# A change to a kernel

A Trainium2 kernel in Tile for eight cores. Each change is traced through the code before it is run; then its result is given, and at the end why.

## The inputs

From the reference program:

~~~python
kernel_name = 'mk_hybrid_d1_jaxref_r8_65cbdb'
~~~

The reference program's inputs, by name, type and shape, before any split over the cores:

~~~text
L0_attn_a_x: bfloat16 [2, 1024, 128]
L0_attn_a_W_qk: bfloat16 [128, 2048]
L0_attn_a_W_out: bfloat16 [1024, 128]
L0_attn_b_W_in: bfloat16 [128, 512]
L0_attn_b_b_in: bfloat16 [512]
L0_attn_b_conv_w: bfloat16 [256, 3]
L0_attn_b_conv_b: bfloat16 [256]
L0_attn_b_W_dt: bfloat16 [256, 64]
L0_attn_b_b_dt: bfloat16 [64]
L0_attn_b_W_B: bfloat16 [256, 64]
L0_attn_b_b_B: bfloat16 [64]
L0_attn_b_W_C: bfloat16 [256, 64]
L0_attn_b_b_C: bfloat16 [64]
L0_attn_b_W_si: bfloat16 [64, 256]
L0_attn_b_b_si: bfloat16 [256]
L0_attn_b_D: bfloat16 [256]
L0_attn_b_W_out: bfloat16 [256, 128]
L0_attn_b_b_out: bfloat16 [128]
L0_ffn_gate_w: bfloat16 [128, 16]
L0_ffn_gate_b: bfloat16 [16]
L0_ffn_shared_wg: bfloat16 [128, 64]
L0_ffn_shared_wu: bfloat16 [128, 64]
L0_ffn_shared_wd: bfloat16 [64, 128]
L0_ffn_experts_wg: bfloat16 [16, 128, 64]
L0_ffn_experts_wu: bfloat16 [16, 128, 64]
L0_ffn_experts_wd: bfloat16 [16, 64, 128]
~~~

## The kernel

This version passes the check below.

~~~python
import contextlib
import concourse.bass as bass
from concourse import mybir
from concourse.expressions import smax
BF = mybir.dt.bfloat16
F32 = mybir.dt.float32
ACT = mybir.ActivationFunctionType
OP = mybir.AluOpType
PSUM = bass.MemoryType.PSUM
ENG = mybir.EngineType
ORDERED = {ENG.PE, ENG.Activation, ENG.DVE, ENG.Pool}
def input_shard_spec():
    return {"L0_attn_a_x": ("core_a", None, None)}
def rsqrt(nc, out, var, half):
    nc.vector.tensor_scalar(out=out, in0=var, scalar1=1e-5, scalar2=None, op0=OP.add)
    nc.gpsimd.tensor_tensor(out=out, in0=out, in1=half, op=OP.pow)
def layer_norm(nc, pool, x, out, half):
    st = pool.tile([128, 2, 6], F32, name="lnst")
    mv = pool.tile([128, 2, 2], F32, name="lnmv")
    rs = pool.tile([128, 2], F32, name="lnrs")
    for t in range(2):
        nc.vector.bn_stats(out=st[:, t, :], in_=x[:, t, :])
        nc.vector.bn_aggr(out=mv[:, t, :], in_=st[:, t, :])
        rsqrt(nc, rs[:, t:t + 1], mv[:, t, 1:2], half[:, 0:1])
    for t in range(2):
        nc.vector.tensor_scalar(out=out[:, t, :], in0=x[:, t, :], scalar1=mv[:, t, 0:1], scalar2=rs[:, t:t + 1], op0=OP.subtract, op1=OP.mult)
def warm_pe(nc, warm, bank, n):
    for k in range(n):
        nc.tensor.matmul(bank, lhsT=warm[:, 0:128], rhs=warm[:], start=True, stop=True)
def kernel(tc, ins, outs):
    nc = tc.nc
    x = ins["L0_attn_a_x"]
    out = outs[0]
    W = {k.replace("L0_attn_a_", "a_").replace("L0_attn_b_", "b_").replace("L0_ffn_", "f_"): (v[:, :, :] if len(v.shape) == 3 else v[:, :] if len(v.shape) == 2 else v[:]) for k, v in ins.items()}
    es = contextlib.ExitStack()
    with es:
        cp = es.enter_context(tc.tile_pool(name="const", bufs=1))
        wk = es.enter_context(tc.tile_pool(name="work", bufs=2))
        js = nc.sync.partition_id() % 4
        xk = cp.tile([128, 8, 128], BF, name="xk")
        xs = x[0].rearrange("(kb p) c -> p kb c", p=128)
        nc.sync.dma_start(out=xk[:, 0:4, :], in_=xs[:, 0:4, :])
        nc.scalar.dma_start(out=xk[:, 4:8, :], in_=xs[:, 4:8, :])
        wqk = cp.tile([128, 2048], BF, name="wqk")
        nc.scalar.dma_start(out=wqk[:, 1024:2048], in_=W["a_W_qk"][:, 1024:2048])
        nc.sync.dma_start(out=wqk[:, 0:1024], in_=W["a_W_qk"][:, 0:1024])
        xo = cp.tile([128, 2, 128], BF, name="xo")
        xv = x[0].rearrange("(i m) c -> i m c", m=128)[:, bass.ds(js * 32, 32), :].rearrange("i (r t) c -> i r (t c)", t=2)
        nc.sync.dma_start(out=xo[:].rearrange("p t c -> p (t c)"), in_=xv)
        def load(name, shape, src):
            t = cp.tile(shape, BF, name=name)
            nc.sync.dma_start(out=t[:], in_=src)
            return t
        wo = load("wo", [128, 8, 128], W["a_W_out"].rearrange("(g r) o -> r g o", r=128))
        win = load("win", [128, 512], W["b_W_in"])
        cwb = cp.tile([128, 256, 3], BF, name="cwb")
        nc.sync.dma_start(out=cwb[:], in_=W["b_conv_w"].rearrange("i k -> (i k)").partition_broadcast(128).rearrange("p (i k) -> p i k", k=3))
        binr = load("binr", [1, 256], W["b_b_in"][0:256].rearrange("(o i) -> o i", o=1))
        convb, bing, binm, Dc, bsi = (load(n, [128, 2], s.rearrange("(h p) -> p h", p=128)) for n, s in (
            ("convb", W["b_conv_b"]), ("bing", W["b_b_in"][256:512]), ("binm", W["b_b_in"][0:256]), ("Dc", W["b_D"]), ("bsi", W["b_b_si"])))
        cw = load("cw", [128, 2, 3], W["b_conv_w"].rearrange("(h p) k -> p h k", p=128))
        bdt = load("bdt", [64, 1], W["b_b_dt"].rearrange("(p o) -> p o", o=1))
        bBr, bCr = (load(n, [1, 64], W["b_b_" + n[1]].rearrange("(o i) -> o i", o=1)) for n in ("bBr", "bCr"))
        wdt, wB, wC = (load("w" + n, [128, 2, 64], W["b_W_" + n].rearrange("(h p) s -> p h s", p=128)) for n in ("dt", "B", "C"))
        wsi = load("wsi", [64, 256], W["b_W_si"])
        wob = load("wob", [128, 2, 128], W["b_W_out"].rearrange("(h p) o -> p h o", p=128))
        bob = load("bob", [128, 128], W["b_b_out"].partition_broadcast(128))
        gw = load("gw", [128, 16], W["f_gate_w"])
        gbias = load("gbias", [128, 16], W["f_gate_b"].partition_broadcast(128))
        swg = load("swg", [128, 64], W["f_shared_wg"])
        swu = load("swu", [128, 64], W["f_shared_wu"])
        swd = load("swd", [64, 128], W["f_shared_wd"])
        ewg = load("ewg", [128, 16, 64], W["f_experts_wg"].rearrange("e d i -> d e i"))
        ewu = load("ewu", [128, 16, 64], W["f_experts_wu"].rearrange("e d i -> d e i"))
        ewd = load("ewd", [128, 8, 128], W["f_experts_wd"].rearrange("(p e) i o -> (e i) p o", e=2))
        hal = cp.tile([128, 8, 16], BF, name="hal")
        allc = cp.tile([64, 8, 16], F32, name="allc")
        every = cp.tile([128, 8, 256], BF, name="every")
        with tc.manual_schedule(engines=ORDERED):
            pid = nc.vector.partition_id()
            jv = pid % 4
            bv = pid // 4
            warm = cp.tile([128, 512], BF, name="warm")
            nc.vector.memset(warm[:], 0.0)
            ident = cp.tile([128, 128], BF, name="ident")
            nc.gpsimd.memset(ident[:], 0.0)
            nc.gpsimd.affine_select(out=ident[:], in_=ident[:], compare_op=OP.not_equal, fill=1.0, base=0, pattern=[[-1, 128]], channel_multiplier=1)
            half = cp.tile([128, 4], F32, name="half")
            nc.gpsimd.memset(half[:], -0.5)
            xn = cp.tile([128, 8, 128], BF, name="xn")
            nc.gpsimd.memset(xn[:, :, 0:1], 1.0)
            cmat = cp.tile([128, 128], BF, name="cmat")
            nc.vector.tensor_copy(out=cmat[:], in_=ident[:])
            nc.vector.memset(cmat[0:1, :], -1.0)
            nc.vector.memset(cmat[0:1, 0:1], 0.0)
            mfull = cp.tile([128, 128], BF, name="mfull")
            nc.gpsimd.memset(mfull[:], 1.0)
            nc.gpsimd.affine_select(out=mfull[:], in_=mfull[:], compare_op=OP.is_ge, fill=0.0, base=0, pattern=[[1, 128]], channel_multiplier=-1)
            mask = cp.tile([128, 2, 2, 16], BF, name="mask")
            def make_mask():
                for k in range(2):
                    nc.vector.tensor_copy(out=mask[:, k, :, :], in_=mfull[:, bass.ds(jv * 32, 32)].rearrange("p (r t) -> p t r", t=2))
            def early_constants():
                nc.gpsimd.memset(sel[:], 0.0)
                sv = sel[:].rearrange("k p (f i) -> k (p f) i", f=2)
                nc.gpsimd.affine_select(out=sv, in_=sv, compare_op=OP.not_equal, fill=1.0, base=0, pattern=[[-1, 16], [0, 64]], channel_multiplier=1)
                nc.gpsimd.tensor_copy(out=identf[:], in_=ident[:])
                prep_steps[0]()
            identf = cp.tile([128, 128], F32, name="identf")
            gwf = cp.tile([128, 16], F32, name="gwf")
            sel = cp.tile([16, 8, 128], BF, name="sel")
            prep = dict(win=win, cwb=cwb, binr=binr, convb=convb, bing=bing, binm=binm, Dc=Dc, bsi=bsi, cw=cw, bdt=bdt, bBr=bBr, bCr=bCr,
                        wdt=wdt, wB=wB, wC=wC, wsi=wsi, wob=wob, bob=bob, ident=ident, half=half, warm=warm)
            x1 = cp.tile([128, 2, 128], F32, name="x1")
            prep_steps = ssm_prep(tc, cp, prep, jv, bv, gw, gwf)
            side = {14 + k: [f] for k, f in enumerate(prep_steps[1:])}
            attention(tc, cp, wk, xk, xn, wqk, wo, ident, cmat, mask, warm, xo, x1, jv, half, make_mask, early_constants, side, identf)
            ffnw = (gwf, gbias, swg, swu, swd, ewg, ewu, ewd, ident, identf, sel, half, warm)
            x2 = cp.tile([128, 2, 128], F32, name="x2")
            x3 = cp.tile([128, 2, 128], F32, name="x3")
            x4 = cp.tile([128, 2, 128], BF, name="x4")
            with tc.collective(replica_groups=[list(range(8))], shared_outs=[hal[:], allc[:], every[:]], sems=3) as cc:
                def gather(k, dst, src):
                    inc = cc.remote_dma_broadcast_einops(dst[:], src, remote_sem=cc.sems[k], repeat="R p f -> S p R f")
                    cc.wait_inc(cc.sems[k], inc, acquire=[dst[:]])
                ffn(tc, wk, x1, x2, ffnw, "f1")
                ssm(tc, wk, x2, x3, prep, lambda s: gather(0, hal, s), lambda s: gather(1, allc, s), hal, allc)
                ffn(tc, wk, x3, x4, ffnw, "f2")
                gather(2, every, x4[:].rearrange("p t c -> p (t c)"))
            ov = out.rearrange("b (i j r t) c -> b j i r (t c)", i=8, j=4, r=16)
            for r in range(8):
                (nc.gpsimd, nc.sync, nc.gpsimd, nc.scalar)[r % 4].dma_start(out=ov[r // 4][r % 4], in_=every[:, r, :])
def attention(tc, cp, wk, xk, xn, wqk, wo, ident, cmat, mask, warm, xo, x1, jv, half, make_mask, early_constants, side, identf):
    nc = tc.nc
    xnT = cp.tile([128, 1024], BF, name="xnT")
    wqT = cp.tile([128, 8, 128], BF, name="wqT")
    wkT = cp.tile([128, 8, 128], BF, name="wkT")
    A = cp.tile([128, 16, 128], BF, name="A")
    Bx = cp.tile([128, 16, 130], BF, name="Bx")
    qA = cp.tile([128, 8, 8, 2, 32], BF, name="qA")
    xq = cp.tile([128, 8, 2, 16], BF, name="xq")
    with tc.tile_pool(name="sp", bufs=4, space=PSUM) as sp, \
            tc.tile_pool(name="up", bufs=2, space=PSUM) as up, \
            tc.tile_pool(name="ptp", bufs=6) as ptp, \
            tc.tile_pool(name="usp", bufs=3) as usp, \
            tc.tile_pool(name="rcp", bufs=4) as rcp:
        def bank(dt=F32):
            return sp.tile([128, 512] if dt == F32 else [128, 1024], dt, name="S")
        copies = {"a": nc.scalar.copy, "v": nc.vector.tensor_copy}
        def wt(dst, off, half, eng):
            wp = bank()
            for k in range(4):
                c = off + (4 * half + k) * 128
                nc.tensor.matmul(wp[:, 128 * k:128 * k + 128], lhsT=wqk[:, c:c + 128], rhs=cmat[:], start=True, stop=True)
            copies[eng](out=dst[:, 4 * half:4 * half + 4, :], in_=wp[:].rearrange("p (a b) -> p a b", b=128))
        def prod(dst, lhs, rhs, g, eng):
            wp = bank()
            for k in range(4):
                h = 8 * (g // 2) + 2 * k + g % 2
                r = slice(64 * (h % 2), 64 * (h % 2) + 64)
                nc.tensor.matmul(wp[:, 128 * k:128 * k + 128], lhsT=lhs[r, h // 2, :], rhs=rhs[r, h // 2, :], start=True, stop=True)
            copies[eng](out=dst[:, 8 * (g // 2) + g % 2:8 * (g // 2) + 8:2, 0:128], in_=wp[:].rearrange("p (a b) -> p a b", b=128))
        def queries(p, eng):
            qp = bank()
            for k in range(2):
                nc.tensor.matmul(qp[:, 256 * k:256 * k + 256], lhsT=A[:, 2 * p + k, :], rhs=xq[:].rearrange("p i t r -> p (i t r)"), start=True, stop=True)
            copies[eng](out=qA[:, p, :, :, :].rearrange("p i h q -> p h i q"), in_=qp[:].rearrange("p (h i q) -> p h i q", h=2, i=8))
        def first_queries():
            for k, eng in ((0, "v"), (1, "a")):
                qp = bank()
                nc.tensor.matmul(qp[:, 0:256], lhsT=A[:, k, :], rhs=xq[:].rearrange("p i t r -> p (i t r)"), start=True, stop=True)
                copies[eng](out=qA[:, 0, :, k, :], in_=qp[:, 0:256].rearrange("p (i q) -> p i q", i=8))
        wps = up.tile([128, 512], F32, name="U")
        def dummies(n):
            for k in range(n):
                nc.tensor.matmul(wps[:], lhsT=warm[:, 0:128], rhs=warm[:], start=True, stop=True)
        dummies(9)
        st = wk.tile([128, 8, 6], F32, name="kst")
        mv = wk.tile([128, 8, 2], F32, name="kmv")
        rs = wk.tile([128, 8], F32, name="krs")
        for hf in range(2):
            g = slice(4 * hf, 4 * hf + 4)
            for k in range(4 * hf, 4 * hf + 4):
                nc.vector.bn_stats(out=st[:, k, :], in_=xk[:, k, :])
            for k in range(4 * hf, 4 * hf + 4):
                nc.vector.bn_aggr(out=mv[:, k, :], in_=st[:, k, :])
            rsqrt(nc, rs[:, g], mv[:, g, 1], half[:])
        def normalize(hf):
            for k in range(4 * hf, 4 * hf + 4):
                nc.vector.tensor_scalar(out=xn[:, k, 1:128], in0=xk[:, k, 1:128], scalar1=mv[:, k, 0:1], scalar2=rs[:, k:k + 1], op0=OP.subtract, op1=OP.mult)
        def trans(hf):
            tp = bank(BF)
            for k in range(4):
                nc.tensor.transpose(out=tp[:, 128 * k:128 * k + 128], in_=xn[:, 4 * hf + k, :], identity=ident[:])
            copies["av"[hf]](out=xnT[:, 512 * hf:512 * hf + 512], in_=tp[:, 0:512])
        wt(wkT, 1024, 0, "a")
        make_mask()
        wt(wqT, 0, 0, "a")
        normalize(0)
        early_constants()
        dummies(2)
        trans(0)
        normalize(1)
        prod(A, wqT, wkT, 0, "a")
        dummies(2)
        trans(1)
        prod(A, wqT, wkT, 1, "a")
        xqs = xnT[:].rearrange("p (i m) -> p i m", m=128)[:, :, bass.ds(jv * 32, 32)].rearrange("p i (r t) -> p i t r", t=2)
        nc.vector.tensor_copy(out=xq[:], in_=xqs)
        dummies(1)
        first_queries()
        nc.gpsimd.memset(Bx[:, :, 128:130], 0.0)
        nc.gpsimd.memset(Bx[0:1, :, 128:129], 1.0)
        blocks = [(p, kbs) for p in range(8) for kbs in ((0,), (7, 1), (6, 2), (5, 3), (4,))]
        S, P, U, UZ = {}, {}, {}, {}
        def score(b, ceil=None):
            p, kbs = blocks[b]
            S[b] = bank()
            o = 0
            for kb in kbs:
                n = 512 - 64 * kb
                nc.tensor.matmul(S[b][:, o:o + n], lhsT=xnT[:, 128 * kb:128 * kb + 128], rhs=qA[:, p, kb:8, :, :].rearrange("p i h q -> p (i h q)"), start=True, stop=True)
                o += n
            P[b] = ptp.tile([128, 512], BF, name="P")
            nc.scalar.activation(out=P[b][:, 0:o], in_=S[b][:, 0:o], func=ACT.Exp, scale=0.125)
            m64 = mask[:].rearrange("p k t r -> p (k t r)")
            if ceil is not None:
                o = 0
                for kb in kbs:
                    nc.vector.tensor_tensor(out=P[b][:, o:o + 64], in0=P[b][:, o:o + 64], in1=ceil[:], op=OP.min)
                    o += 512 - 64 * kb
            elif len(kbs) == 1:
                nc.gpsimd.tensor_tensor(out=P[b][:, 0:64], in0=P[b][:, 0:64], in1=m64, op=OP.mult)
            else:
                n = 512 - 64 * kbs[0]
                d = P[b][:, 0:2 * n].rearrange("p (a c) -> p a c", c=n)[:, :, 0:64]
                nc.gpsimd.tensor_tensor(out=d, in0=d, in1=m64.unsqueeze(1).to_broadcast([128, 2, 64]), op=OP.mult)
        def values(b):
            p, kbs = blocks[b]
            if kbs[0] == 0:
                U[p] = up.tile([128, 512], F32, name="U")
            o = 0
            for kb in kbs:
                n = 512 - 64 * kb
                nc.tensor.matmul(U[p][:, 64 * kb:512], lhsT=xn[:, kb, :], rhs=P[b][:, o:o + n], start=(kb == 0), stop=(kb == 4), skip_group_check=True)
                o += n
            if kbs[0] == 4:
                us = usp.tile([128, 4, 8, 16], BF, name="us")
                nc.vector.tensor_copy(out=us[:].rearrange("p a i r -> p i a r"), in_=U[p][:].rearrange("p (i a r) -> p i a r", i=8, a=4))
                UZ[p] = us
        def project(p, k):
            h = 2 * p + k
            zt = up.tile([128, 2, 129], F32, name="Z")
            for t in range(2):
                nc.tensor.matmul(zt[:, t, :], lhsT=UZ[p][:, 2 * k + t, :, :].rearrange("p i r -> p (i r)"), rhs=Bx[:, h, 0:129], start=True, stop=True)
            rc = rcp.tile([128, 2], F32, name="rc")
            nc.vector.reciprocal(out=rc[:], in_=zt[:, :, 128])
            for t in range(2):
                nc.vector.scalar_tensor_tensor(out=x1[:, t, :], in0=zt[:, t, 0:128], scalar=rc[:, t:t + 1], in1=(xo if h == 0 else x1)[:, t, :], op0=OP.mult, op1=OP.add)
        for b in range(3):
            score(b)
        extra = {0: [lambda: queries(1, "v")], 1: [lambda: prod(Bx, wkT, wo, 0, "v")], 2: [lambda: prod(Bx, wkT, wo, 1, "v")],
                 3: [lambda: wt(wkT, 1024, 1, "a")], 4: [lambda: wt(wqT, 0, 1, "v")], 5: [lambda: queries(2, "v")],
                 7: [lambda: prod(A, wqT, wkT, 2, "a")], 8: [lambda: queries(3, "v")], 9: [lambda: prod(A, wqT, wkT, 3, "a")],
                 11: [lambda: prod(Bx, wkT, wo, 2, "a")], 12: [lambda: prod(Bx, wkT, wo, 3, "v")]}
        for p in range(4, 8):
            extra.setdefault(5 * p - 7, []).append(lambda p=p: queries(p, "v"))
        for b, fs in side.items():
            extra.setdefault(b, []).extend(fs)
        flag = {}
        def norm_products(g):
            if g == 0:
                flag["G"] = bank()
            for h in range(8 * g, 8 * g + 8):
                nc.tensor.matmul(flag["G"][:, 0:128], lhsT=A[:, h, :], rhs=A[:, h, :], start=(h == 0), stop=(h == 15), skip_group_check=True)
        def norm_trace():
            sq = wk.tile([128, 128], F32, name="sq")
            flag["tr"] = wk.tile([128, 1], F32, name="tr")
            nc.vector.scalar_tensor_tensor(out=sq[:], in0=flag["G"][:, 0:128], scalar=1.0, in1=identf[:], op0=OP.mult, op1=OP.mult, accum_out=flag["tr"][:])
        def norm_flag():
            one = bank()
            nc.tensor.matmul(one[0:1, 0:1], lhsT=flag["tr"][:], rhs=onesf[:], start=True, stop=True)
            fi = wk.tile([1, 1], mybir.dt.int32, name="fi")
            nc.vector.tensor_scalar(out=fi[:], in0=one[0:1, 0:1], scalar1=16.0, scalar2=None, op0=OP.is_le)
            flag["fi"] = fi
        def norm_load():
            flag["v"] = nc.values_load(flag["fi"][:], engines=list(ORDERED), min_val=0, max_val=1)
        onesf = wk.tile([128, 1], F32, name="onesf")
        nc.gpsimd.memset(onesf[:], 1.0)
        extra.setdefault(29, []).append(lambda: norm_products(0))
        extra.setdefault(30, []).append(lambda: norm_products(1))
        extra.setdefault(30, []).append(norm_trace)
        extra.setdefault(31, []).append(norm_flag)
        extra.setdefault(34, []).append(norm_load)
        for b in range(len(blocks)):
            for f in extra.get(b, []):
                f()
            if b + 3 < len(blocks):
                score(b + 3)
            values(b)
            if b >= 7 and b % 5 in (2, 3):
                project(b // 5 - 1, b % 5 - 2)
        def next_table():
            nc.scalar.activation(out=warm[0:1, 1:2], in_=P[len(blocks) - 1][0:1, 0:1], func=ACT.Silu)
        next_table()
        for k in range(2):
            project(7, k)
        def subtract_maxima():
            kidx = cp.tile([128, 1024], F32, name="kidx")
            nc.gpsimd.iota(kidx[:], pattern=[[1, 1024]], base=0, channel_multiplier=0, allow_small_or_imprecise_dtypes=True)
            trow = cp.tile([1, 2, 8, 16], F32, name="trow")
            nc.vector.tensor_copy(out=trow[:].rearrange("p t i r -> p i t r"), in_=kidx[0:1, :].rearrange("p (i m) -> p i m", m=128)[:, :, bass.ds(jv * 32, 32)].rearrange("p i (r t) -> p i t r", t=2))
            later = cp.tile([128, 2, 1024], F32, name="later")
            for t in range(2):
                tk = bank()
                nc.tensor.matmul(tk[:, 0:1], lhsT=trow[:, t, :, :].rearrange("p i r -> p (i r)"), rhs=onesf[0:1, :], start=True, stop=True)
                tok = rcp.tile([128, 1], F32, name="tok")
                nc.vector.tensor_scalar(out=tok[:], in0=tk[:, 0:1], scalar1=0.5, scalar2=None, op0=OP.add)
                nc.vector.tensor_scalar(out=later[:, t, :], in0=kidx[:], scalar1=tok[:], scalar2=-1e30, op0=OP.is_gt, op1=OP.mult)
            for p in range(8):
                for k in range(2):
                    for t in range(2):
                        qs = qA[:, p, :, k, 16 * t:16 * t + 16]
                        qc = ptp.tile([128, 8, 16], BF, name="qc")
                        nc.vector.tensor_copy(out=qc[:], in_=qs)
                        ms = ptp.tile([128, 1024], F32, name="ms")
                        for hf in range(2):
                            sb = bank()
                            nc.tensor.matmul(sb[:], lhsT=qc[:].rearrange("p i r -> p (i r)"), rhs=xnT[:, 512 * hf:512 * hf + 512], start=True, stop=True)
                            nc.vector.tensor_tensor(out=ms[:, 512 * hf:512 * hf + 512], in0=sb[:], in1=later[:, t, 512 * hf:512 * hf + 512], op=OP.add)
                        m = rcp.tile([128, 1], F32, name="m")
                        nc.vector.reduce_max(out=m[:], in_=ms[:], axis=mybir.AxisListType.X)
                        mt = bank()
                        nc.tensor.matmul(mt[0:1, 0:128], lhsT=m[:], rhs=identf[:], start=True, stop=True)
                        nc.vector.tensor_scalar(out=qA[0:1, p, :, k, 16 * t:16 * t + 16], in0=mt[0:1, 0:128].rearrange("p (i r) -> p i r", r=16), scalar1=-1.0, scalar2=None, op0=OP.mult)
        with tc.If(flag["v"] < 1):
            subtract_maxima()
            ceil = cp.tile([128, 64], BF, name="ceil")
            nc.vector.tensor_scalar(out=ceil[:], in0=mask[:].rearrange("p k t r -> p (k t r)"), scalar1=3e38, scalar2=None, op0=OP.mult)
            for b in range(len(blocks)):
                score(b, ceil)
                values(b)
                if b % 5 == 4:
                    for k in range(2):
                        project(b // 5, k)
            next_table()
def ffn(tc, wk, xin, xout, weights, name):
    nc = tc.nc
    gwf, gbias, swg, swu, swd, ewg, ewu, ewd, ident, identf, sel, half, warm = weights
    with tc.tile_pool(name=name + "s", bufs=1) as fp, \
            tc.tile_pool(name=name + "w", bufs=4) as fw, \
            tc.tile_pool(name=name + "p", bufs=6, space=PSUM) as ps, \
            tc.tile_pool(name=name + "q", bufs=1, space=PSUM) as ps1:
        def bank():
            return ps.tile([128, 512], F32, name="k")
        yp = ps1.tile([128, 2, 128], F32, name="yp")
        ys = ps1.tile([128, 2, 128], F32, name="ys")
        warm_pe(nc, warm, bank()[:], 9)
        h = fp.tile([128, 2, 128], F32, name="h")
        layer_norm(nc, wk, xin, h, half)
        hT = fp.tile([128, 256], BF, name="hT")
        hTf = fp.tile([128, 256], F32, name="hTf")
        tps = [bank() for t in range(2)]
        for t in range(2):
            nc.tensor.transpose(out=tps[t][:, 0:128], in_=h[:, t, :], identity=identf[:])
        cs = [slice(0, 128), slice(128, 256)]
        nc.vector.tensor_copy(out=hTf[:, cs[0]], in_=tps[0][:, 0:128])
        nc.scalar.copy(out=hT[:, cs[1]], in_=tps[1][:, 0:128])
        nc.vector.tensor_copy(out=hTf[:, cs[1]], in_=tps[1][:, 0:128])
        nc.scalar.copy(out=hT[:, cs[0]], in_=tps[0][:, 0:128])
        rp = bank()
        for t in range(2):
            nc.tensor.matmul(rp[:, 16 * t:16 * t + 16], lhsT=hTf[:, cs[t]], rhs=gwf[:], start=True, stop=True)
        sh = bank()
        nc.tensor.matmul(sh[0:64, 0:256], lhsT=swg[:], rhs=hT[:], start=True, stop=True)
        nc.tensor.matmul(sh[0:64, 256:512], lhsT=swu[:], rhs=hT[:], start=True, stop=True)
        gu = {}
        def up(q):
            gu[q] = (bank(), bank())
            for w, dst in ((ewg, gu[q][0]), (ewu, gu[q][1])):
                for k in range(2):
                    p = 2 * q + k
                    nc.tensor.matmul(dst[:, 256 * k:256 * k + 256], lhsT=w[:, 2 * p:2 * p + 2, :].rearrange("p a b -> p (a b)"), rhs=hT[:], start=True, stop=True)
        sg, ag = {}, {}
        def silu(q):
            sg[q] = fw.tile([128, 512], BF, name="sg")
            nc.scalar.activation(out=sg[q][:], in_=gu[q][0][:], func=ACT.Silu)
        def times_u(q, eng):
            ag[q] = fw.tile([128, 512], BF, name="ag")
            eng.tensor_tensor(out=ag[q][:], in0=sg[q][:], in1=gu[q][1][:], op=OP.mult)
        up(0)
        up(1)
        z = fp.tile([128, 2, 16], F32, name="z")
        nc.vector.tensor_tensor(out=z[:], in0=rp[:, 0:32].rearrange("p (t e) -> p t e", t=2), in1=gbias[:].unsqueeze(1).to_broadcast([128, 2, 16]), op=OP.add)
        th = fp.tile([128, 2, 16], F32, name="th")
        nc.scalar.activation(out=th[:], in_=z[:], func=ACT.Tanh, scale=0.5)
        nc.gpsimd.tensor_scalar(out=th[:], in0=th[:], scalar1=0.5, scalar2=0.5, op0=OP.mult, op1=OP.add)
        sgs = fp.tile([64, 256], BF, name="sgs")
        nc.scalar.activation(out=sgs[:], in_=sh[0:64, 0:256], func=ACT.Silu)
        res = fp.tile([128, 2, 128], F32, name="res")
        nc.gpsimd.tensor_tensor(out=res[:], in0=xin[:], in1=h[:], op=OP.add)
        top = fp.tile([128, 2, 8], F32, name="top")
        rep = fp.tile([128, 2, 16], F32, name="rep")
        for t in range(2):
            nc.vector.max(out=top[:, t, :], in_=z[:, t, :])
        nc.vector.memset(top[:, :, 2:8], -3e38)
        for t in range(2):
            nc.vector.match_replace(out=rep[:, t, :], in_to_replace=top[:, t, :], in_values=z[:, t, :], imm_value=3e38)
        den = fp.tile([128, 2], F32, name="den")
        G = fp.tile([128, 2, 16], BF, name="G")
        for t in range(2):
            nc.vector.scalar_tensor_tensor(out=G[:, t, :], in0=rep[:, t, :], scalar=3e38, in1=th[:, t, :], op0=OP.is_ge, op1=OP.mult, accum_out=den[:, t:t + 1])
        silu(0)
        silu(1)
        gp = ps.tile([128, 1024], BF, name="k")
        for t in range(2):
            nc.tensor.transpose(out=gp[0:16, 128 * t:128 * t + 128], in_=G[:, t, :], identity=ident[:])
        up(2)
        times_u(0, nc.vector)
        GT = fp.tile([16, 256], BF, name="GT")
        nc.vector.tensor_copy(out=GT[:], in_=gp[0:16, 0:256])
        silu(2)
        asd = fp.tile([64, 256], BF, name="asd")
        nc.vector.tensor_tensor(out=asd[:], in0=sgs[:], in1=sh[0:64, 256:512], op=OP.mult)
        bc = {}
        def gate(q):
            bc[q] = bank()
            for k in range(2):
                nc.tensor.matmul(bc[q][:, 256 * k:256 * k + 256], lhsT=sel[:, 2 * q + k, :], rhs=GT[:], start=True, stop=True)
        gate(0)
        up(3)
        times_u(1, nc.vector)
        gate(1)
        for t in range(2):
            nc.tensor.matmul(ys[:, t, :], lhsT=asd[:, cs[t]], rhs=swd[:], start=(t == 0), stop=(t == 1), skip_group_check=True)
        a, gb = {}, {}
        def times_gate(q, eng):
            a[q] = fw.tile([128, 512], BF, name="a")
            eng.tensor_tensor(out=a[q][:], in0=ag[q][:], in1=gb[q][:], op=OP.mult)
        def copy_gate(q):
            gb[q] = fw.tile([128, 512], BF, name="gb")
            nc.scalar.copy(out=gb[q][:], in_=bc[q][:])
        def down(q):
            for k in range(2):
                for t in range(2):
                    nc.tensor.matmul(yp[:, t, :], lhsT=a[q][:, 256 * k + 128 * t:256 * k + 128 * t + 128], rhs=ewd[:, 2 * q + k, :], start=(q == 1 and k == 0 and t == 0), stop=(q == 3 and k == 1), skip_group_check=True)
        copy_gate(0)
        silu(3)
        times_gate(0, nc.gpsimd)
        copy_gate(1)
        times_u(2, nc.vector)
        times_gate(1, nc.vector)
        gate(2)
        copy_gate(2)
        times_u(3, nc.vector)
        down(1)
        gate(3)
        copy_gate(3)
        times_gate(2, nc.vector)
        nc.vector.tensor_scalar(out=den[:], in0=den[:], scalar1=1e-37, scalar2=None, op0=OP.max)
        down(0)
        down(2)
        times_gate(3, nc.vector)
        nc.vector.reciprocal(out=den[:], in_=den[:])
        nc.vector.tensor_tensor(out=res[:], in0=ys[:], in1=res[:], op=OP.add)
        down(3)
        for t in range(2):
            nc.vector.scalar_tensor_tensor(out=xout[:, t, :], in0=yp[:, t, :], scalar=den[:, t:t + 1], in1=res[:, t, :], op0=OP.mult, op1=OP.add)
def ssm_prep(tc, cp, d, jv, bv, gw, gwf):
    nc = tc.nc
    T = lambda shape, dt, name: d.setdefault(name, cp.tile(shape, dt, name=name))
    wtap, btap, fb = T([128, 3, 256], BF, "wtap"), T([1, 3, 256], BF, "btap"), T([128, 12], F32, "fb")
    wBh, bBh, woh = T([128, 2, 64], BF, "wBh"), T([1, 64], BF, "bBh"), T([128, 2, 128], BF, "woh")
    o64, c64, ones = T([64, 64], BF, "o64"), T([64, 64], BF, "c64"), T([1, 256], BF, "ones")
    zc, am, ast = T([64, 33], F32, "zc"), T([64, 8, 32], F32, "am"), T([64, 8, 32], F32, "ast")
    vfull, vhalo, vneg = T([128, 4, 8, 2], BF, "vfull"), T([128, 8, 2], BF, "vhalo"), T([1, 8, 2], BF, "vneg")
    wsic = T([64, 256], BF, "wsic")
    def constants():
        nc.gpsimd.memset(o64[:], 1.0 / 64)
        nc.gpsimd.tensor_tensor(out=c64[:], in0=d["ident"][0:64, 0:64], in1=o64[:], op=OP.subtract)
        nc.gpsimd.memset(ones[:], 1.0)
        nc.gpsimd.memset(zc[:], 0.0)
        nc.gpsimd.memset(am[:, :, 0:1], 0.0)
        nc.gpsimd.memset(ast[:], 0.0)
        nc.gpsimd.memset(vfull[:], 1.0)
        nc.gpsimd.memset(vfull[:, 0, 0, :], 0.0)
    def registers():
        d["off"] = nc.vector.snap(smax(16 * (bv * 4 + (jv + 3) % 4) - 2 * smax(1 - jv, 0), 0), min_val=0, max_val=112)
        d["b4"] = nc.vector.snap(bv * 4, min_val=0, max_val=4)
        d["jv"] = nc.vector.snap(jv, min_val=0, max_val=3)
        nc.vector.tensor_copy(out=vhalo[:], in_=vfull[:, bass.ds(d["jv"], 1), :, :].rearrange("p o i r -> p (o i) r"))
        nc.vector.tensor_scalar(out=vneg[:], in0=vhalo[0:1], scalar1=1.0, scalar2=None, op0=OP.subtract)
    def taps(k):
        nc.vector.tensor_tensor(out=wtap[:, k, :], in0=d["win"][:, 0:256], in1=d["cwb"][:, :, k], op=OP.mult)
        if k < 2:
            nc.vector.tensor_tensor(out=btap[:, k, :], in0=d["binr"][:], in1=d["cwb"][0:1, :, k], op=OP.mult)
    def halves():
        nc.vector.tensor_scalar(out=wBh[:], in0=d["wB"][:], scalar1=0.5, scalar2=None, op0=OP.mult)
        nc.vector.tensor_scalar(out=bBh[:], in0=d["bBr"][:], scalar1=0.5, scalar2=None, op0=OP.mult)
        nc.vector.tensor_scalar(out=woh[:], in0=d["wob"][:], scalar1=0.5, scalar2=None, op0=OP.mult)
    def biases(k):
        ts = nc.vector.tensor_scalar
        if k == 0:
            nc.vector.tensor_tensor(out=fb[:, 10:12], in0=d["cw"][:, :, 0], in1=d["cw"][:, :, 1], op=OP.add)
            ts(out=fb[:, 6:8], in0=d["bing"][:], scalar1=0.5, scalar2=None, op0=OP.mult)
        elif k == 1:
            nc.vector.tensor_tensor(out=fb[:, 10:12], in0=fb[:, 10:12], in1=d["cw"][:, :, 2], op=OP.add)
            ts(out=fb[0:64, 8:9], in0=d["bdt"][:], scalar1=0.5, scalar2=None, op0=OP.mult)
        elif k == 2:
            nc.vector.tensor_tensor(out=fb[:, 10:12], in0=fb[:, 10:12], in1=d["binm"][:], op=OP.mult)
            nc.vector.tensor_copy(out=fb[:, 2:4], in_=d["Dc"][:])
            nc.vector.tensor_copy(out=gwf[:], in_=gw[:])
        else:
            nc.vector.tensor_tensor(out=fb[:, 0:2], in0=fb[:, 10:12], in1=d["convb"][:], op=OP.add)
            nc.vector.tensor_copy(out=fb[:, 4:6], in_=d["bsi"][:])
    return ([constants, registers] + [lambda k=k: taps(k) for k in range(3)] + [halves] + [lambda k=k: biases(k) for k in range(4)])
def ssm(tc, wk, x2, x3, w, send_halo, send_state, hal, allc):
    nc = tc.nc
    fb, am, ast, zc, woh = w["fb"], w["am"], w["ast"], w["zc"], w["woh"]
    with tc.tile_pool(name="ss", bufs=1) as sp, tc.tile_pool(name="ssp", bufs=1, space=PSUM) as ps:
        wsp = ps.tile([64, 256], F32, name="pA")
        nc.tensor.matmul(wsp[:], lhsT=w["c64"][:], rhs=w["wsi"][:], start=True, stop=True)
        nc.scalar.copy(out=w["wsic"][:], in_=wsp[:])
        warm_pe(nc, w["warm"], ps.tile([128, 512], F32, name="pE")[:], 6)
        h = sp.tile([128, 2, 128], BF, name="h")
        layer_norm(nc, wk, x2, h, w["half"])
        tp = ps.tile([128, 2, 128], BF, name="pB")
        for t in range(2):
            nc.tensor.transpose(out=tp[:, t, :], in_=h[:, t, :], identity=w["ident"][:])
        hm = sp.tile([128, 8, 2], BF, name="hm")
        nc.vector.tensor_copy(out=hm[:].rearrange("p i t -> p t i"), in_=tp[:].rearrange("p t (i r) -> p t i r", r=16)[:, :, :, 15])
        send_halo(hm[:].rearrange("p i t -> p (i t)"))
        x2b = sp.tile([128, 2, 128], F32, name="x2b")
        nc.gpsimd.tensor_tensor(out=x2b[:], in0=x2[:], in1=w["bob"][:].unsqueeze(1).to_broadcast([128, 2, 128]), op=OP.add)
        hT = sp.tile([128, 8, 34], BF, name="hT")
        nc.scalar.copy(out=hT[:, :, 2:34].rearrange("p i (r t) -> p t i r", t=2), in_=tp[:].rearrange("p t (i r) -> p t i r", r=16))
        xp = [ps.tile([128, 8, 32], F32, name="pC"), ps.tile([128, 8, 32], F32, name="pG")]
        xm = sp.tile([128, 2, 256], BF, name="xm")
        nc.vector.tensor_tensor(out=hT[:, :, 0:2], in0=hal[:].rearrange("p a b -> p (a b)")[:, bass.ds(w["off"], 16)].rearrange("p (i r) -> p i r", r=2), in1=w["vhalo"][:], op=OP.mult)
        for hh in range(2):
            c = slice(128 * hh, 128 * hh + 128)
            for k in (2, 1, 0):
                nc.tensor.matmul(xp[hh][:, :, 2 - k:32], lhsT=w["wtap"][:, k, c], rhs=hT[:, :, 2:32 + k], start=(k == 2), stop=False, skip_group_check=True)
                if k < 2:
                    nc.tensor.matmul(xp[hh][:, :, 0:2 - k], lhsT=w["btap"][:, k, c], rhs=w["vneg"][:, :, k:2], start=False, stop=False, skip_group_check=True)
            for k in (1, 0):
                nc.tensor.matmul(xp[hh][:, :, 0:2 - k], lhsT=w["wtap"][:, k, c], rhs=hT[:, :, k:2], start=False, stop=(k == 0), skip_group_check=True)
            nc.scalar.activation(out=xm[:, hh, :], in_=xp[hh][:].rearrange("p i r -> p (i r)"), func=ACT.Silu, bias=fb[:, hh:hh + 1])
        bp = ps.tile([64, 256], F32, name="pE")
        cpp = ps.tile([64, 256], F32, name="pF")
        nc.tensor.matmul(bp[:], lhsT=w["bBh"][:], rhs=w["ones"][:], start=True, stop=False)
        nc.tensor.matmul(cpp[:], lhsT=w["bCr"][:], rhs=w["ones"][:], start=True, stop=False)
        gp = ps.tile([128, 2, 256], F32, name="pD")
        tg = sp.tile([128, 2, 256], BF, name="tg")
        dp = ps.tile([64, 256], F32, name="pA")
        for dst, wt in ((dp, "wdt"), (bp, "wBh"), (cpp, "wC")):
            for hh in range(2):
                nc.tensor.matmul(dst[:], lhsT=w[wt][:, hh, :], rhs=xm[:, hh, :], start=(hh == 0 and dst is dp), stop=(hh == 1))
        for hh in range(2):
            nc.tensor.matmul(gp[:, hh, :], lhsT=w["win"][:, 256 + 128 * hh:384 + 128 * hh], rhs=hT[:, :, 2:34], start=True, stop=True)
        t_ = sp.tile([64, 8, 32], F32, name="t_")
        fl = lambda v: v.rearrange("p i r -> p (i r)")
        nc.scalar.activation(out=fl(t_[:]), in_=dp[:], func=ACT.Tanh, scale=0.5, bias=fb[0:64, 8:9])
        bt = sp.tile([64, 8, 32], F32, name="bt")
        pl = sp.tile([64, 2, 8, 32], F32, name="pl")
        nc.vector.tensor_scalar(out=am[:, :, 1:32], in0=t_[:, :, 1:32], scalar1=-0.5, scalar2=0.5, op0=OP.mult, op1=OP.add)
        nc.gpsimd.tensor_scalar(out=ast[:, :, 0:1], in0=t_[:, :, 0:1], scalar1=-0.5, scalar2=0.5, op0=OP.mult, op1=OP.add)
        nc.vector.scalar_tensor_tensor(out=fl(bt[:]), in0=fl(t_[:]), scalar=1.0, in1=bp[:], op0=OP.add, op1=OP.mult)
        nc.vector.tensor_tensor_scan(out=fl(pl[:, 0]), data0=fl(am[:]), data1=fl(ast[:]), initial=0.0, op0=OP.mult, op1=OP.add)
        nc.vector.tensor_tensor_scan(out=fl(pl[:, 1]), data0=fl(am[:]), data1=fl(bt[:]), initial=0.0, op0=OP.mult, op1=OP.add)
        mine = sp.tile([64, 2, 8], F32, name="mine")
        nc.vector.tensor_copy(out=mine[:], in_=pl[:, :, :, 31])
        send_state(mine[:].rearrange("p a i -> p (a i)"))
        dx = sp.tile([128, 2, 256], BF, name="dx")
        qx = sp.tile([128, 2, 256], BF, name="qx")
        for hh in range(2):
            nc.scalar.activation(out=tg[:, hh, :], in_=gp[:, hh, :], func=ACT.Tanh, scale=0.5, bias=fb[:, 6 + hh:7 + hh])
        for hh in range(2):
            nc.scalar.activation(out=dx[:, hh, :], in_=xm[:, hh, :], func=ACT.Identity, scale=fb[:, 2 + hh:3 + hh], bias=fb[:, 4 + hh:5 + hh])
        sg = sp.tile([128, 2, 256], BF, name="sg")
        nc.vector.tensor_scalar(out=sg[:], in0=tg[:], scalar1=1.0, scalar2=None, op0=OP.add)
        nc.vector.tensor_tensor(out=qx[:], in0=dx[:], in1=sg[:], op=OP.mult)
        pc = sp.tile([64, 16, 4], F32, name="pc")
        nc.vector.tensor_copy(out=pc[:], in_=allc[:, bass.ds(w["b4"], 4), :].rearrange("p j f -> p f j"))
        nc.vector.tensor_tensor_scan(out=zc[:, 1:33], data0=pc[:, 0:8, :].rearrange("p i j -> p (i j)"), data1=pc[:, 8:16, :].rearrange("p i j -> p (i j)"), initial=0.0, op0=OP.mult, op1=OP.add)
        cin = sp.tile([64, 8], F32, name="cin")
        nc.vector.tensor_tensor(out=cin[:], in0=ast[:, :, 0], in1=zc[:, 0:32].rearrange("p (i j) -> p i j", j=4)[:, :, bass.ds(w["jv"], 1)].rearrange("p i o -> p (i o)"), op=OP.mult)
        nc.vector.tensor_tensor(out=bt[:, :, 0], in0=bt[:, :, 0], in1=cin[:], op=OP.add)
        stt = sp.tile([64, 8, 32], F32, name="stt")
        nc.vector.tensor_tensor_scan(out=fl(stt[:]), data0=fl(am[:]), data1=fl(bt[:]), initial=0.0, op0=OP.mult, op1=OP.add)
        y = sp.tile([64, 256], BF, name="y")
        nc.vector.tensor_tensor(out=y[:], in0=fl(stt[:]), in1=cpp[:], op=OP.mult)
        qo = ps.tile([128, 2, 128], F32, name="pD")
        for t in range(2):
            for hh in range(2):
                nc.tensor.matmul(qo[:, t, :], lhsT=qx[:, hh, t:256:2], rhs=woh[:, hh, :], start=(hh == 0), stop=(hh == 1))
        warm_pe(nc, w["warm"], ps.tile([128, 512], F32, name="pB")[:], 6)
        yc = ps.tile([64, 256], F32, name="pA")
        nc.tensor.matmul(yc[:], lhsT=w["c64"][:], rhs=y[:], start=True, stop=True)
        sip = ps.tile([128, 2, 256], F32, name="pC")
        for hh in range(2):
            nc.tensor.matmul(sip[:, hh, :], lhsT=w["wsic"][:, 128 * hh:128 * hh + 128], rhs=y[:], start=True, stop=True)
        y3 = sp.tile([128, 2, 256], BF, name="y3")
        ysq = sp.tile([64, 256], BF, name="ysq")
        nc.scalar.activation(out=ysq[:], in_=yc[:], func=ACT.Square)
        nc.vector.tensor_tensor(out=x2b[:], in0=qo[:], in1=x2b[:], op=OP.add)
        vp = ps.tile([128, 2], F32, name="pE")
        for t in range(2):
            nc.tensor.matmul(vp[:, t:t + 1], lhsT=ysq[:, t:256:2], rhs=w["o64"][:, 0:1], start=(t == 0), stop=(t == 1), skip_group_check=True)
        rs = sp.tile([128, 2], F32, name="rs")
        nc.vector.tensor_tensor(out=y3[:, 0, :], in0=sip[:, 0, :], in1=sg[:, 0, :], op=OP.mult)
        rsqrt(nc, rs[:], vp[:], w["half"][:, 0:2])
        nc.vector.tensor_tensor(out=y3[:, 1, :], in0=sip[:, 1, :], in1=sg[:, 1, :], op=OP.mult)
        yo = ps.tile([128, 2, 128], F32, name="pF")
        for t in range(2):
            for hh in range(2):
                nc.tensor.matmul(yo[:, t, :], lhsT=y3[:, hh, t:256:2], rhs=woh[:, hh, :], start=(hh == 0), stop=(hh == 1))
        for t in range(2):
            nc.vector.scalar_tensor_tensor(out=x3[:, t, :], in0=yo[:, t, :], scalar=rs[:, t:t + 1], in1=x2b[:, t, :], op0=OP.mult, op1=OP.add)
~~~

## The check

Each version is built for the chip and then run in the instruction-level simulator with its race detector on. The run must end, and the outputs must be finite and agree with the reference within bounds. A version can fail by a data race, a semaphore race, a deadlock, NaN or inf, wrong values, a read of memory that it has not written, or a refusal by the build. The simulator fills memory that was never written with NaN and refuses most reads of bytes that still belong to an earlier tile. Tile gives a tile its slot at its first write; tiles of one tag take their slots in the order in which the code first writes them, while other ready work may be reordered; a deadlock over slots is found when the kernel is built. The race detector takes semaphore waits and drains, with what follows from them, as order. Queue order serves between TensorE's matmuls and transposes, except in the row-tile case below; on another engine it does not order a compute instruction's write after an earlier compute instruction's read, whatever the distance. It also counts as data races, when nothing orders them, two engines on one PSUM bank and 32-partition quadrant, reads included; two matmuls from different row tiles of one tiling mode into one bank and quadrant; and two Pool instructions in which different Q7 cores both read or both write the same 16 partitions, the cores being counted from each operand's start partition. A wait on an engine's compute instruction covers its earlier compute instructions. Most reads of SBUF or PSUM bytes last written under another tensor's name are refused, padding included.

## Change 1, to the kernel above

~~~diff
--- before.py
+++ after.py
@@ -213,7 +213,7 @@
         nc.gpsimd.memset(Bx[0:1, :, 128:129], 1.0)
         blocks = [(p, kbs) for p in range(8) for kbs in ((0,), (7, 1), (6, 2), (5, 3), (4,))]
         S, P, U, UZ = {}, {}, {}, {}
-        def score(b, ceil=None):
+        def score(b):
             p, kbs = blocks[b]
             S[b] = bank()
             o = 0
@@ -224,12 +224,7 @@
             P[b] = ptp.tile([128, 512], BF, name="P")
             nc.scalar.activation(out=P[b][:, 0:o], in_=S[b][:, 0:o], func=ACT.Exp, scale=0.125)
             m64 = mask[:].rearrange("p k t r -> p (k t r)")
-            if ceil is not None:
-                o = 0
-                for kb in kbs:
-                    nc.vector.tensor_tensor(out=P[b][:, o:o + 64], in0=P[b][:, o:o + 64], in1=ceil[:], op=OP.min)
-                    o += 512 - 64 * kb
-            elif len(kbs) == 1:
+            if len(kbs) == 1:
                 nc.gpsimd.tensor_tensor(out=P[b][:, 0:64], in0=P[b][:, 0:64], in1=m64, op=OP.mult)
             else:
                 n = 512 - 64 * kbs[0]
@@ -249,14 +244,15 @@
                 nc.vector.tensor_copy(out=us[:].rearrange("p a i r -> p i a r"), in_=U[p][:].rearrange("p (i a r) -> p i a r", i=8, a=4))
                 UZ[p] = us
         def project(p, k):
-            h = 2 * p + k
+            normalized_output(UZ[p], k, Bx[:, 2 * p + k, 0:129], xo if p + k == 0 else x1)
+        def normalized_output(us, k, bh, acc):
             zt = up.tile([128, 2, 129], F32, name="Z")
             for t in range(2):
-                nc.tensor.matmul(zt[:, t, :], lhsT=UZ[p][:, 2 * k + t, :, :].rearrange("p i r -> p (i r)"), rhs=Bx[:, h, 0:129], start=True, stop=True)
+                nc.tensor.matmul(zt[:, t, :], lhsT=us[:, 2 * k + t, :, :].rearrange("p i r -> p (i r)"), rhs=bh, start=True, stop=True)
             rc = rcp.tile([128, 2], F32, name="rc")
             nc.vector.reciprocal(out=rc[:], in_=zt[:, :, 128])
             for t in range(2):
-                nc.vector.scalar_tensor_tensor(out=x1[:, t, :], in0=zt[:, t, 0:128], scalar=rc[:, t:t + 1], in1=(xo if h == 0 else x1)[:, t, :], op0=OP.mult, op1=OP.add)
+                nc.vector.scalar_tensor_tensor(out=x1[:, t, :], in0=zt[:, t, 0:128], scalar=rc[:, t:t + 1], in1=acc[:, t, :], op0=OP.mult, op1=OP.add)
         for b in range(3):
             score(b)
         extra = {0: [lambda: queries(1, "v")], 1: [lambda: prod(Bx, wkT, wo, 0, "v")], 2: [lambda: prod(Bx, wkT, wo, 1, "v")],
@@ -284,7 +280,7 @@
             nc.vector.tensor_scalar(out=fi[:], in0=one[0:1, 0:1], scalar1=16.0, scalar2=None, op0=OP.is_le)
             flag["fi"] = fi
         def norm_load():
-            flag["v"] = nc.values_load(flag["fi"][:], engines=list(ORDERED), min_val=0, max_val=1)
+            flag["v"] = nc.values_load(flag["fi"][:], engines=list(ORDERED) + [ENG.SP], min_val=0, max_val=1)
         onesf = wk.tile([128, 1], F32, name="onesf")
         nc.gpsimd.memset(onesf[:], 1.0)
         extra.setdefault(29, []).append(lambda: norm_products(0))
@@ -305,7 +301,7 @@
         next_table()
         for k in range(2):
             project(7, k)
-        def subtract_maxima():
+        def with_maxima():
             kidx = cp.tile([128, 1024], F32, name="kidx")
             nc.gpsimd.iota(kidx[:], pattern=[[1, 1024]], base=0, channel_multiplier=0, allow_small_or_imprecise_dtypes=True)
             trow = cp.tile([1, 2, 8, 16], F32, name="trow")
@@ -317,12 +313,18 @@
                 tok = rcp.tile([128, 1], F32, name="tok")
                 nc.vector.tensor_scalar(out=tok[:], in0=tk[:, 0:1], scalar1=0.5, scalar2=None, op0=OP.add)
                 nc.vector.tensor_scalar(out=later[:, t, :], in0=kidx[:], scalar1=tok[:], scalar2=-1e30, op0=OP.is_gt, op1=OP.mult)
-            for p in range(8):
+            ceil = cp.tile([128, 64], BF, name="ceil")
+            nc.vector.tensor_scalar(out=ceil[:], in0=mask[:].rearrange("p k t r -> p (k t r)"), scalar1=3e38, scalar2=None, op0=OP.mult)
+            nc.vector.tensor_copy(out=x1[:], in_=xo[:])
+            with tc.For_i(0, 8, 1) as p:
+                qp = ptp.tile([128, 8, 2, 32], BF, name="qp")
+                nc.vector.tensor_copy(out=qp[:], in_=qA[:, bass.ds(p, 1), :, :, :].rearrange("p o i h q -> p (o i) h q"))
+                bp = ptp.tile([128, 2, 130], BF, name="bp")
+                nc.vector.tensor_copy(out=bp[:], in_=Bx[:, bass.ds(2 * p, 2), :])
                 for k in range(2):
                     for t in range(2):
-                        qs = qA[:, p, :, k, 16 * t:16 * t + 16]
                         qc = ptp.tile([128, 8, 16], BF, name="qc")
-                        nc.vector.tensor_copy(out=qc[:], in_=qs)
+                        nc.vector.tensor_copy(out=qc[:], in_=qp[:, :, k, 16 * t:16 * t + 16])
                         ms = ptp.tile([128, 1024], F32, name="ms")
                         for hf in range(2):
                             sb = bank()
@@ -332,17 +334,22 @@
                         nc.vector.reduce_max(out=m[:], in_=ms[:], axis=mybir.AxisListType.X)
                         mt = bank()
                         nc.tensor.matmul(mt[0:1, 0:128], lhsT=m[:], rhs=identf[:], start=True, stop=True)
-                        nc.vector.tensor_scalar(out=qA[0:1, p, :, k, 16 * t:16 * t + 16], in0=mt[0:1, 0:128].rearrange("p (i r) -> p i r", r=16), scalar1=-1.0, scalar2=None, op0=OP.mult)
+                        nc.vector.tensor_scalar(out=qp[0:1, :, k, 16 * t:16 * t + 16], in0=mt[0:1, 0:128].rearrange("p (i r) -> p i r", r=16), scalar1=-1.0, scalar2=None, op0=OP.mult)
+                Up = up.tile([128, 512], F32, name="U")
+                for kb in range(8):
+                    n = 512 - 64 * kb
+                    sb = bank()
+                    nc.tensor.matmul(sb[:, 0:n], lhsT=xnT[:, 128 * kb:128 * kb + 128], rhs=qp[:, kb:8, :, :].rearrange("p i h q -> p (i h q)"), start=True, stop=True)
+                    pb = ptp.tile([128, 512], BF, name="P")
+                    nc.scalar.activation(out=pb[:, 0:n], in_=sb[:, 0:n], func=ACT.Exp, scale=0.125)
+                    nc.vector.tensor_tensor(out=pb[:, 0:64], in0=pb[:, 0:64], in1=ceil[:], op=OP.min)
+                    nc.tensor.matmul(Up[:, 64 * kb:512], lhsT=xn[:, kb, :], rhs=pb[:, 0:n], start=(kb == 0), stop=(kb == 7), skip_group_check=True)
+                us = usp.tile([128, 4, 8, 16], BF, name="us")
+                nc.vector.tensor_copy(out=us[:].rearrange("p a i r -> p i a r"), in_=Up[:].rearrange("p (i a r) -> p i a r", i=8, a=4))
+                for k in range(2):
+                    normalized_output(us, k, bp[:, k, 0:129], x1)
         with tc.If(flag["v"] < 1):
-            subtract_maxima()
-            ceil = cp.tile([128, 64], BF, name="ceil")
-            nc.vector.tensor_scalar(out=ceil[:], in0=mask[:].rearrange("p k t r -> p (k t r)"), scalar1=3e38, scalar2=None, op0=OP.mult)
-            for b in range(len(blocks)):
-                score(b, ceil)
-                values(b)
-                if b % 5 == 4:
-                    for k in range(2):
-                        project(b // 5, k)
+            with_maxima()
             next_table()
 def ffn(tc, wk, xin, xout, weights, name):
     nc = tc.nc
~~~

### Trace

1. The hunks in order.
 (a) `score` loses its `ceil` argument and the `OP.min` branch; the two Pool mask branches stay (tags "S", "P").
 (b) `project` becomes a call of `normalized_output(us, k, bh, acc)`; tags "Z", "rc", tile `x1`.
 (c) `values_load` of `fi` gains `ENG.SP`.
 (d) `subtract_maxima` becomes `with_maxima`; `ceil` moves into it, and `x1` is reset by a copy of `xo`.
 (e) The Python loop over `p` becomes `tc.For_i(0, 8, 1)`, with new tiles `qp` [128,8,2,32] and `bp` [128,2,130] in `ptp`, filled by register-offset copies from `qA` and `Bx`.
 (f) The negative maxima go into `qp` instead of `qA`.
 (g) Scores, exp, ceiling and values are done in the loop, one `kb` at a time, with tags "S", "P", "U", "us".
 (h) The `If` body is now `with_maxima()` and `next_table()`.

2. Hunk (a). The main pass calls `score(b)` and `score(b + 3)`, always with `ceil` None, so it takes the same arms as before. No remaining caller passes `ceil`; the loop over blocks that did is removed. Nothing changes for the forty main blocks.

3. Hunk (b), by values. p=0, k=0: `p + k == 0`, so `acc` is `xo`, and h was 0. p=0, k=1: sum 1, `x1`, h was 1. p=7, k=1: `Bx[:, 15, 0:129]`, h was 15. `in1=acc[:, t, :]` is [128,128], as before. `UZ[p]` is set in `values` at the block with kbs (4,), b=5p+4; `project(p, ·)` runs at b=5p+7 and 5p+8, later. The last two calls follow b=39. This is the same instruction stream.

4. Hunk (c). `fi` is written by DVE in `norm_flag` at b=31 and loaded at b=34, so the bytes exist under that name. SP is not among `ORDERED`; can it wait on something that waits on it? SP's earlier work is loads into `const` tiles with bufs=1, which need no slot from the attention. The flag depends on `A`, hence on `cmat` and on `wqk`, whose loads come earlier in the trace. SP's output DMAs come after the last gather. No cycle appears: SP waits for DVE's flag, and DVE waits only for loads that do not depend on the flag. The loop's back edge is a barrier over all engines, so SP must take the same branch as the other four, and the added load gives it that register.

5. Does the flag agree between engines and cores? All five load the same int32 element, and the value is 0 or 1, within the given bounds. The sum in `norm_products` is over `A`, made from replicated weights, so each core decides alike. The collective opens after attention anyway.

6. Hunk (d). `ceil` is 64 bf16 columns from `mask` times 3e38: 0 or a large finite bf16. `mask` is written by `make_mask` long before. `x1[:] <- xo[:]` is bf16 to fp32, shapes [128,2,128] both. Does it race with the main pass's last `x1` writes? Those are DVE `scalar_tensor_tensor` instructions on the same tile; Tile records the write-after-write and puts in the wait. The reset replaces the h==0 choice, which a traced loop body could not make, so the sum starts at `xo` and not at the rejected result.

7. Hunk (e), bounds. p=0: `qA[:, 0:1]`, `Bx[:, 0:2]`. p=4: `qA[:, 4:5]`, `Bx[:, 8:10]`. p=7: `qA[:, 7:8]`, `Bx[:, 14:16]` of 16. `qA` row p is 8·2·32 = 512 contiguous elements, equal to `qp`. `bp` takes 2·130 elements; columns 128:130 of `Bx` were set by the two Pool memsets and 0:128 by `prod`, so all are written. The later steps stay inside the row, and dim 0 alone gives the partitions, as the Trainium skill's SBUF page demands. Both are DVE copies, SBUF to SBUF.

8. Hunk (f). For each (k, t) `qc` copies `qp[:, :, k, 16t:16t+16]`, 8·16 columns, before row 0 of the same range is written. Is that write after the earlier read ordered? The chain is `qc` copy, PE matmul, DVE add and max, PE matmul into `mt`, DVE write: semaphore waits cross the engines four times. (k,t)=(1,1) touches other columns than (0,0), so no maximum is taken from changed data. `qp` is a copy, so `qA` keeps its content.

9. Hunk (g), kb by kb. kb=0: n=512, `Up[:, 0:512]`, start True. kb=3: n=320, `Up[:, 192:512]`, start False. kb=7: n=64, `Up[:, 448:512]`, stop True. The first matmul covers the whole 2 KiB bank and sets all its bits, so the rest accumulate, as the Trainium skill's PSUM page gives the rule. The row order (i h q) with 64 columns per i puts the diagonal block at `pb[:, 0:64]`, where `ceil` (k t r) applies: h=k, q=16t+r. An inf above the diagonal becomes min(inf, 0)=0. `us` reads (i a r) with a=2h+t, and `normalized_output` uses 2k+t. The order of `kb` differs from the blocks', which only changes the order of fp32 adds.

10. PSUM slots: "S" 4, "U" 2 and "Z" 2 make 8 banks, unchanged. `Up` takes a "U" slot; `U[6]` and `U[7]` were read into `us` tiles before. `sb` and `mt` are each read and then free.

11. Slots of "P", bufs=6. `next_table()` in the `If` still reads `P[len(blocks) - 1]`, which is now the main pass's tile 39, not one from the fallback. Does the loop overwrite it or wait for it for ever? A tile is released after all its accessors, so tile 39 keeps one slot through the loop. Slots come from a free pool, so the eight `pb` tiles go through the other five; each `pb` is freed by its own values matmul, before more than one is needed at a time. No `pb` must have slot 39's, and the read finds tile 39's bytes, column 0 of row 0. It only feeds a dummy Silu into `warm[0:1, 1:2]`.

12. Space: `qp` is 1024 B times 6 and `bp` 520 B plus padding times 6, near 10 KiB for the life of attention. The large tiles, `ms` at 24 KiB, `later` and `qA` at 8 KiB each, were there; const and ptp together stay around half of 208 KiB.

13. Weighing. The main pass is unchanged. The riskiest new accesses are the read of `P[39]` after a loop that allocates tag "P", closed by release after the last accessor and the free pool, and the loop nested in an `If`, whose barrier needs SP, closed by the added `ENG.SP`. What remains is the builder's treatment of a loop in a branch under the manual schedule, which the lines do not show to fail. The forecast is a pass.

Verdict before the run: it passes the check (chance of passing: 75 in 100).

### Result

The version deadlocked.

~~~text
concourse.bass_interp.DeadlockException: Deadlock detected!
Tile P_992 (needed by I-917, BassTileLoopBlock from kernel.py::319) is waiting for a slot of tag 'P' (without tag= or offset=, a tile's tag is its name) of pool 'ptp' (bufs=6); only 1 of that tag's slots is held (by P_857), but this control-flow block can't start until as many are free as its body uses.
If the tiles on a line above must be live at the same time, raise bufs= for their tag or give some of them another tag.
Core 0, ins I-1054, InstActivation from kernel.py::300 deadlocked waiting for instruction I-917, BassTileLoopBlock from kernel.py::319 to start in instruction I-1054
Core 0, ins I-1807, BassTileRelease from test.py::544 deadlocked waiting for instruction I-941, InstTensorTensor from kernel.py::332 to complete in instruction I-1807
Core 0, ins I-1807, BassTileRelease from test.py::544 deadlocked waiting for instruction I-938, InstTensorTensor from kernel.py::332 to complete in instruction I-1807
Core 0, ins I-1812, BassTileRelease from /
~~~

## Trying a fix

Tile P_992, needed by loop block I-917, waits for tag 'P' of pool 'ptp', of whose 6 slots only P_857 holds one. The block starts only when as many are free as its body uses. One traced body makes eight `pb` tiles named "P", so likely it asks for all 6, and 5 are free. P_857 is likely `P[39]`: I-1054, an activation of line 300, is `next_table()` after the loop, and waits for I-917 to start. Its read of `P[len(blocks) - 1]` holds the slot. I-941 and I-938 of line 332 are adds in the loop; the message is cut. Before the change `score(b, ceil)` replaced `P[39]`; `pb` does not, so step 11 is wrong. The fallback's Silu has to read a tile outside the loop's tags. `ident` serves, and `bufs` stays.

~~~diff
--- before.py
+++ after.py
@@ -297,7 +297,7 @@
             if b >= 7 and b % 5 in (2, 3):
                 project(b // 5 - 1, b % 5 - 2)
-        def next_table():
-            nc.scalar.activation(out=warm[0:1, 1:2], in_=P[len(blocks) - 1][0:1, 0:1], func=ACT.Silu)
-        next_table()
+        def next_table(src):
+            nc.scalar.activation(out=warm[0:1, 1:2], in_=src, func=ACT.Silu)
+        next_table(P[len(blocks) - 1][0:1, 0:1])
         for k in range(2):
             project(7, k)
@@ -351,5 +351,5 @@
         with tc.If(flag["v"] < 1):
             with_maxima()
-            next_table()
+            next_table(ident[0:1, 0:1])
 def ffn(tc, wk, xin, xout, weights, name):
     nc = tc.nc
~~~

The last reader of `P[39]` is now the main pass's Silu or values matmul, so all 6 slots are free before the `If`. The loop's other pool tags, "S", "U", "Z", "us", "rc", "qp", "bp", "qc", "ms" and "m", have no tile read after it. `ident` is a finite constant with one slot of its own, so no space is added. The remaining risk is a fault the deadlock hid in the nested loop, its register offsets or its barrier. A pass is likely. Chance of passing: 82 in 100.

The patched version passed the check.

The run confirms that, once the read after the loop leaves tag "P", the version builds and passes; the patched version was not run on a chip. The message has one of the 6 slots held and the other 5 not enough, so the block asks for all 6. The only read that the patch takes off tag "P" is the one of `P[39]`, which bears out that `P_857` is that tile. The patch cures the fault for the check, with the loop kept. The original fallback's Silu read a tile written by the fallback's Exp; change 1 had already lost that data tie, since `P[39]` is the main pass's, and the patch does not restore it. Activation's program order under `manual_schedule` keeps the Silu after the loop. The main call's new argument changes nothing there.

## Why change 1 failed

The deciding rule is in the message: a control-flow block "can't start until as many are free as its body uses". A tile made before a loop and read after it keeps its slot across the loop where something keeps that read behind the loop, as Activation's program order under `manual_schedule` does here, so its tag has to hold that tile and the body's whole need together. Before the change the branch was unrolled Python with no inner block, and `score(b, ceil)` set `P[b]` again there, so its `next_table()` read a tile of the branch itself.

On a chip. The build stops while the instructions are being ordered, so no program exists and nothing reaches a chip.

The trace in hindsight. Step 11 went wrong. It found the right place, that `next_table()` "still reads `P[len(blocks) - 1]`, which is now the main pass's tile 39", and that the slot stays held through the loop. It then assumed that the loop takes slots tile by tile: "the eight `pb` tiles go through the other five". That can hold for unrolled code, not for a block that must find its slots free before it starts.

The printed code gave the counts: `bufs=6`, eight `pb` tiles per body, one outside tile live across the loop. The exact slot rule appears only in the message.

Space, which step 12 counted, played no part in the fault. Step 13 named the right access and closed it with the same assumption. Its other worry, a loop in a branch under the manual schedule, was no fault for the check: the patched version keeps that nesting and passes.

To carry over. When unrolled code becomes a `For_i` body, list each pool tag the body writes and look for a tile of that tag made before the loop and read after it; the message shows the block needs its slots free before it starts.
